# Engine choice for evacuating the attention accumulator from PSUM in the first attention layer

A Trainium2 kernel in Tile, reviewed for correctness before it was run.

## The reference

~~~python
import numpy as np
import jax
import jax.numpy as jnp
def _softmax(x, axis=-1):
    return jax.nn.softmax(x, axis=axis)
def _gelu(x):
    return jax.nn.gelu(x, approximate=True)
def _silu(x):
    return jax.nn.silu(x)
def _sigmoid(x):
    return jax.nn.sigmoid(x)
def _layernorm(x, axis=-1, eps=1e-05):
    m = jnp.mean(x, axis=axis, keepdims=True)
    v = jnp.var(x, axis=axis, keepdims=True)
    return (x - m) / jnp.sqrt(v + eps)
def _scatter_add(tgt, idx, src, axis=0):
    return tgt.at[idx].add(src)
def _segment_sum(src, seg, n):
    return jax.ops.segment_sum(src, seg, n)
kernel_name = 'mk_sandwich_d2_jaxref_r8_be8f3e'
def setup_inputs(seed: int=0):
    np.random.seed(seed)
    _w = jnp.asarray
    def _L0_attn_setup():
        import jax, jax.numpy as jnp
        import numpy as np
        B, T, D, H = (1, 512, 128, 16)
        DK = D // H
        SCALE = 1.0 / float(np.sqrt(DK))
        NEG = -1000000000.0
        key = jax.random.key(seed)
        k1, k2, k3 = jax.random.split(key, 3)
        x = jax.random.normal(k1, (B, T, D), dtype=jnp.float32)
        Wqkv = jax.random.normal(k2, (3 * D, D), dtype=jnp.float32) * 0.02
        Wout = jax.random.normal(k3, (D, D), dtype=jnp.float32) * 0.02
        return {'x': x, 'Wqkv': Wqkv, 'Wout': Wout}
    _L0_attn_in = _L0_attn_setup()
    def _L0_ffn_setup():
        import jax, jax.numpy as jnp
        import numpy as np
        B, T, C = (2, 256, 128)
        H, D = (16, 64)
        CR = 8
        R = C // CR
        ROPE = D // 2
        NOPE = D - ROPE
        E, K, I, S = (8, 2, 64, 1)
        THETA = 100000.0
        EPS = 1e-05
        def _rmsnorm(x, w):
            rms = jnp.sqrt(jnp.mean(x * x, axis=-1, keepdims=True) + EPS)
            return w * (x / rms)
        def _rope(xh):
            d = xh.shape[-1]
            t = jnp.arange(xh.shape[2], dtype=jnp.float32)
            freqs = 1.0 / THETA ** (jnp.arange(0, d, 2, dtype=jnp.float32) / d)
            ang = jnp.outer(t, freqs)
            cos, sin = (jnp.cos(ang), jnp.sin(ang))
            xr = xh.reshape(xh.shape[:-1] + (d // 2, 2))
            x0, x1 = (xr[..., 0], xr[..., 1])
            rot = jnp.stack([x0 * cos - x1 * sin, x0 * sin + x1 * cos], axis=-1)
            return rot.reshape(xh.shape)
        def _attention(x, Wq, Wkva, Wkvb, Wo):
            b, t, _ = x.shape
            q = (x @ Wq).reshape(b, t, H, D).transpose(0, 2, 1, 3)
            ckv = x @ Wkva
            kv_latent, k_rope = (ckv[:, :, :R], ckv[:, :, R:])
            kv = (kv_latent @ Wkvb).reshape(b, t, H, NOPE).transpose(0, 2, 1, 3)
            k_rope = jnp.broadcast_to(k_rope[:, None, :, :], (b, H, t, ROPE))
            q_nope, q_rope = (q[..., :NOPE], q[..., NOPE:])
            q = jnp.concatenate([q_nope, _rope(q_rope)], axis=-1)
            k = jnp.concatenate([kv, _rope(k_rope)], axis=-1)
            v = jnp.concatenate([kv, jnp.zeros_like(k_rope)], axis=-1)
            att = jnp.einsum('bhqd,bhkd->bhqk', q, k) / jnp.sqrt(jnp.float32(D))
            mask = jnp.tril(jnp.ones((t, t), dtype=bool))
            att = jnp.where(mask, att, jnp.float32(-jnp.inf))
            att = jax.nn.softmax(att, axis=-1)
            y = jnp.einsum('bhqk,bhkd->bhqd', att, v)
            y = y.transpose(0, 2, 1, 3).reshape(b, t, H * D)
            return y @ Wo
        def _experts(x_flat, Wg, Wu, Wd):
            g = jax.nn.silu(jnp.einsum('nc,eci->nei', x_flat, Wg))
            u = jnp.einsum('nc,eci->nei', x_flat, Wu)
            return jnp.einsum('nei,eic->nec', g * u, Wd)
        def _moe(x, Wgate, expert_bias, Wg, Wu, Wd, sWg, sWu, sWd):
            b, t, c = x.shape
            xf = x.reshape(-1, c)
            shared = jnp.mean(_experts(xf, sWg, sWu, sWd), axis=1)
            logits = xf @ Wgate + expert_bias
            probs = jax.nn.softmax(logits, axis=-1)
            topk_p, topk_i = jax.lax.top_k(probs, K)
            topk_p = topk_p / jnp.sum(topk_p, axis=-1, keepdims=True)
            comb = jnp.sum(jax.nn.one_hot(topk_i, E, dtype=xf.dtype) * topk_p[..., None], axis=1)
            routed = jnp.einsum('ne,nec->nc', comb, _experts(xf, Wg, Wu, Wd))
            return (shared + routed).reshape(b, t, c)
        key = jax.random.key(seed)
        ks = jax.random.split(key, 16)
        w = lambda k, shp: jax.random.normal(k, shp, dtype=jnp.float32) * 0.02
        return {'x': jax.random.normal(ks[0], (B, T, C), dtype=jnp.float32), 'w_ln1': jnp.ones((C,), jnp.float32), 'Wq': w(ks[1], (C, H * D)), 'Wkva': w(ks[2], (C, R + ROPE)), 'Wkvb': w(ks[3], (R, H * NOPE)), 'Wo': w(ks[4], (H * D, C)), 'w_ln2': jnp.ones((C,), jnp.float32), 'Wgate': w(ks[5], (C, E)), 'expert_bias': jnp.zeros((E,), jnp.float32), 'Wg': w(ks[6], (E, C, I)), 'Wu': w(ks[7], (E, C, I)), 'Wd': w(ks[8], (E, I, C)), 'sWg': w(ks[9], (S, C, I)), 'sWu': w(ks[10], (S, C, I)), 'sWd': w(ks[11], (S, I, C))}
    _L0_ffn_in = _L0_ffn_setup()
    def _L1_attn_setup():
        import jax, jax.numpy as jnp
        import numpy as np
        N_HEAD = 16
        key = jax.random.key(seed)
        k1, k2 = jax.random.split(key)
        B, T, C = (4, 256, 128)
        x = jax.random.normal(k1, (B, T, C), dtype=jnp.float32)
        w_qkv = jax.random.normal(k2, (C, 3 * C), dtype=jnp.float32) * (1.0 / np.sqrt(C))
        return {'x': x, 'w_qkv': w_qkv}
    _L1_attn_in = _L1_attn_setup()
    def _L1_ffn_setup():
        import jax, jax.numpy as jnp
        import numpy as np
        D_MODEL, D_FF, RANK = (128, 512, 32)
        B, S = (4, 512)
        key = jax.random.key(seed)
        ks = jax.random.split(key, 7)
        return {'x': jax.random.normal(ks[0], (B, S, D_MODEL), dtype=jnp.float32), 'U1': jax.random.normal(ks[1], (D_MODEL, RANK), dtype=jnp.float32) * 0.02, 'V1': jax.random.normal(ks[2], (RANK, D_FF), dtype=jnp.float32) * 0.02, 'b1': jnp.zeros((D_FF,), dtype=jnp.float32), 'U2': jax.random.normal(ks[3], (D_FF, RANK), dtype=jnp.float32) * 0.02, 'V2': jax.random.normal(ks[4], (RANK, D_MODEL), dtype=jnp.float32) * 0.02, 'b2': jnp.zeros((D_MODEL,), dtype=jnp.float32)}
    _L1_ffn_in = _L1_ffn_setup()
    _d = {'L0_attn_x': _L0_attn_in['x'], 'L0_attn_Wqkv': _L0_attn_in['Wqkv'], 'L0_attn_Wout': _L0_attn_in['Wout'], 'L0_ffn_w_ln1': _L0_ffn_in['w_ln1'], 'L0_ffn_Wq': _L0_ffn_in['Wq'], 'L0_ffn_Wkva': _L0_ffn_in['Wkva'], 'L0_ffn_Wkvb': _L0_ffn_in['Wkvb'], 'L0_ffn_Wo': _L0_ffn_in['Wo'], 'L0_ffn_w_ln2': _L0_ffn_in['w_ln2'], 'L0_ffn_Wgate': _L0_ffn_in['Wgate'], 'L0_ffn_expert_bias': _L0_ffn_in['expert_bias'], 'L0_ffn_Wg': _L0_ffn_in['Wg'], 'L0_ffn_Wu': _L0_ffn_in['Wu'], 'L0_ffn_Wd': _L0_ffn_in['Wd'], 'L0_ffn_sWg': _L0_ffn_in['sWg'], 'L0_ffn_sWu': _L0_ffn_in['sWu'], 'L0_ffn_sWd': _L0_ffn_in['sWd'], 'L1_attn_w_qkv': _L1_attn_in['w_qkv'], 'L1_ffn_U1': _L1_ffn_in['U1'], 'L1_ffn_V1': _L1_ffn_in['V1'], 'L1_ffn_b1': _L1_ffn_in['b1'], 'L1_ffn_U2': _L1_ffn_in['U2'], 'L1_ffn_V2': _L1_ffn_in['V2'], 'L1_ffn_b2': _L1_ffn_in['b2']}
    _x0 = _d['L0_attn_x']
    _d['L0_attn_x'] = jax.random.normal(jax.random.fold_in(jax.random.key(seed), 1), (4, 1024, 128), dtype=_x0.dtype)
    del _x0
    return _d
def reference(L0_attn_x, L0_attn_Wqkv, L0_attn_Wout, L0_ffn_w_ln1, L0_ffn_Wq, L0_ffn_Wkva, L0_ffn_Wkvb, L0_ffn_Wo, L0_ffn_w_ln2, L0_ffn_Wgate, L0_ffn_expert_bias, L0_ffn_Wg, L0_ffn_Wu, L0_ffn_Wd, L0_ffn_sWg, L0_ffn_sWu, L0_ffn_sWd, L1_attn_w_qkv, L1_ffn_U1, L1_ffn_V1, L1_ffn_b1, L1_ffn_U2, L1_ffn_V2, L1_ffn_b2):
    def _L0_attn_ref(x, Wqkv, Wout):
        import jax, jax.numpy as jnp
        import numpy as np
        B, T, D, H = (1, 512, 128, 16)
        DK = D // H
        SCALE = 1.0 / float(np.sqrt(DK))
        NEG = -1000000000.0
        b, t, d = x.shape
        qkv = jnp.einsum('btd,ed->bte', x, Wqkv)
        qkv = qkv.reshape(b, t, 3, H, DK).transpose(2, 0, 3, 1, 4)
        q, k, v = (qkv[0], qkv[1], qkv[2])
        scores = jnp.einsum('bhtd,bhsd->bhts', q, k) * SCALE
        scores = jnp.clip(scores, -10.0, 10.0)
        mask = jnp.triu(jnp.full((t, t), NEG, dtype=scores.dtype), k=1)
        scores = scores + mask[None, None, :, :]
        attn = jax.nn.softmax(scores, axis=-1)
        out = jnp.einsum('bhts,bhsd->bhtd', attn, v)
        out = out.transpose(0, 2, 1, 3).reshape(b, t, d)
        return jnp.einsum('btd,ed->bte', out, Wout)
    def _L0_ffn_ref(x, w_ln1, Wq, Wkva, Wkvb, Wo, w_ln2, Wgate, expert_bias, Wg, Wu, Wd, sWg, sWu, sWd):
        import jax, jax.numpy as jnp
        import numpy as np
        B, T, C = (2, 256, 128)
        H, D = (16, 64)
        CR = 8
        R = C // CR
        ROPE = D // 2
        NOPE = D - ROPE
        E, K, I, S = (8, 2, 64, 1)
        THETA = 100000.0
        EPS = 1e-05
        def _rmsnorm(x, w):
            rms = jnp.sqrt(jnp.mean(x * x, axis=-1, keepdims=True) + EPS)
            return w * (x / rms)
        def _rope(xh):
            d = xh.shape[-1]
            t = jnp.arange(xh.shape[2], dtype=jnp.float32)
            freqs = 1.0 / THETA ** (jnp.arange(0, d, 2, dtype=jnp.float32) / d)
            ang = jnp.outer(t, freqs)
            cos, sin = (jnp.cos(ang), jnp.sin(ang))
            xr = xh.reshape(xh.shape[:-1] + (d // 2, 2))
            x0, x1 = (xr[..., 0], xr[..., 1])
            rot = jnp.stack([x0 * cos - x1 * sin, x0 * sin + x1 * cos], axis=-1)
            return rot.reshape(xh.shape)
        def _attention(x, Wq, Wkva, Wkvb, Wo):
            b, t, _ = x.shape
            q = (x @ Wq).reshape(b, t, H, D).transpose(0, 2, 1, 3)
            ckv = x @ Wkva
            kv_latent, k_rope = (ckv[:, :, :R], ckv[:, :, R:])
            kv = (kv_latent @ Wkvb).reshape(b, t, H, NOPE).transpose(0, 2, 1, 3)
            k_rope = jnp.broadcast_to(k_rope[:, None, :, :], (b, H, t, ROPE))
            q_nope, q_rope = (q[..., :NOPE], q[..., NOPE:])
            q = jnp.concatenate([q_nope, _rope(q_rope)], axis=-1)
            k = jnp.concatenate([kv, _rope(k_rope)], axis=-1)
            v = jnp.concatenate([kv, jnp.zeros_like(k_rope)], axis=-1)
            att = jnp.einsum('bhqd,bhkd->bhqk', q, k) / jnp.sqrt(jnp.float32(D))
            mask = jnp.tril(jnp.ones((t, t), dtype=bool))
            att = jnp.where(mask, att, jnp.float32(-jnp.inf))
            att = jax.nn.softmax(att, axis=-1)
            y = jnp.einsum('bhqk,bhkd->bhqd', att, v)
            y = y.transpose(0, 2, 1, 3).reshape(b, t, H * D)
            return y @ Wo
        def _experts(x_flat, Wg, Wu, Wd):
            g = jax.nn.silu(jnp.einsum('nc,eci->nei', x_flat, Wg))
            u = jnp.einsum('nc,eci->nei', x_flat, Wu)
            return jnp.einsum('nei,eic->nec', g * u, Wd)
        def _moe(x, Wgate, expert_bias, Wg, Wu, Wd, sWg, sWu, sWd):
            b, t, c = x.shape
            xf = x.reshape(-1, c)
            shared = jnp.mean(_experts(xf, sWg, sWu, sWd), axis=1)
            logits = xf @ Wgate + expert_bias
            probs = jax.nn.softmax(logits, axis=-1)
            topk_p, topk_i = jax.lax.top_k(probs, K)
            topk_p = topk_p / jnp.sum(topk_p, axis=-1, keepdims=True)
            comb = jnp.sum(jax.nn.one_hot(topk_i, E, dtype=xf.dtype) * topk_p[..., None], axis=1)
            routed = jnp.einsum('ne,nec->nc', comb, _experts(xf, Wg, Wu, Wd))
            return (shared + routed).reshape(b, t, c)
        x = x + _attention(_rmsnorm(x, w_ln1), Wq, Wkva, Wkvb, Wo)
        residual = x
        xn = _rmsnorm(x, w_ln2)
        x_out = _moe(xn, Wgate, expert_bias, Wg, Wu, Wd, sWg, sWu, sWd)
        return residual + x_out
    def _L1_attn_ref(x, w_qkv):
        import jax, jax.numpy as jnp
        import numpy as np
        N_HEAD = 16
        B, T, C = x.shape
        H = N_HEAD
        D = C // H
        qkv = x @ w_qkv
        q, k, v = jnp.split(qkv, 3, axis=2)
        q = q.reshape(B, T, H, D).transpose(0, 2, 1, 3)
        k = k.reshape(B, T, H, D).transpose(0, 2, 1, 3)
        v = v.reshape(B, T, H, D).transpose(0, 2, 1, 3)
        scale = np.float32(1.0 / np.sqrt(D))
        att = jnp.einsum('bhqd,bhkd->bhqk', q, k) * scale
        causal = jnp.tril(jnp.ones((T, T), dtype=bool))
        att = jnp.where(causal, att, -jnp.inf)
        att = jax.nn.softmax(att, axis=-1)
        out = jnp.einsum('bhqk,bhkd->bhqd', att, v)
        return out.transpose(0, 2, 1, 3).reshape(B, T, C)
    def _L1_ffn_ref(x, U1, V1, b1, U2, V2, b2):
        import jax, jax.numpy as jnp
        import numpy as np
        D_MODEL, D_FF, RANK = (128, 512, 32)
        B, S = (4, 512)
        P = jnp.einsum('bsd,dr->bsr', x, U1)
        H = jax.nn.gelu(jnp.einsum('bsr,rf->bsf', P, V1) + b1)
        Q = jnp.einsum('bsf,fr->bsr', H, U2)
        return jnp.einsum('bsr,rd->bsd', Q, V2) + b2
    x = L0_attn_x
    x = x + _layernorm(_L0_attn_ref(_layernorm(x, axis=-1), L0_attn_Wqkv, L0_attn_Wout), axis=-1)
    x = x + _layernorm(_L0_ffn_ref(_layernorm(x, axis=-1), L0_ffn_w_ln1, L0_ffn_Wq, L0_ffn_Wkva, L0_ffn_Wkvb, L0_ffn_Wo, L0_ffn_w_ln2, L0_ffn_Wgate, L0_ffn_expert_bias, L0_ffn_Wg, L0_ffn_Wu, L0_ffn_Wd, L0_ffn_sWg, L0_ffn_sWu, L0_ffn_sWd), axis=-1)
    x = x + _layernorm(_L1_attn_ref(_layernorm(x, axis=-1), L1_attn_w_qkv), axis=-1)
    x = x + _layernorm(_L1_ffn_ref(_layernorm(x, axis=-1), L1_ffn_U1, L1_ffn_V1, L1_ffn_b1, L1_ffn_U2, L1_ffn_V2, L1_ffn_b2), axis=-1)
    return x
_drawn_inputs = setup_inputs
def setup_inputs(seed=0):
    import zlib
    import numpy as np
    out = dict(_drawn_inputs(seed))
    spreads = {'L0_ffn_w_ln1': (1.0, 0.6),
     'L0_ffn_w_ln2': (1.0, 0.6),
     'L0_ffn_expert_bias': (0.0, 0.8),
     'L1_ffn_b1': (0.0, 0.8),
     'L1_ffn_b2': (0.0, 0.331)}
    factors = {'L0_ffn_Wq': 8.0,
     'L0_ffn_Wkva': 8.0,
     'L0_ffn_Wkvb': 8.0,
     'L0_ffn_Wo': 8.0,
     'L0_ffn_Wgate': 8.0,
     'L0_ffn_Wg': 8.0,
     'L0_ffn_Wu': 8.0,
     'L0_ffn_Wd': 8.0,
     'L0_ffn_sWg': 8.0,
     'L0_ffn_sWu': 8.0,
     'L0_ffn_sWd': 8.0,
     'L1_ffn_U1': 8.0,
     'L1_ffn_V1': 8.0,
     'L1_ffn_U2': 5.726,
     'L1_ffn_V2': 6.014}
    for name, (base, spread) in spreads.items():
        noise = np.random.default_rng([zlib.crc32(name.encode()), seed]).standard_normal(out[name].shape)
        drawn = base * np.exp(spread * noise) if base else spread * noise
        out[name] = jnp.asarray(drawn.astype(out[name].dtype))
    for name, factor in factors.items():
        out[name] = (out[name] * factor).astype(out[name].dtype)
    return out
~~~

## The kernel before

This version passed the check below.

Parts that the change does not touch are left out, as marked.

~~~python
import math
from collections import deque
from contextlib import ExitStack
import concourse.bass as bass
import concourse.tile as tile
from concourse import mybir
from concourse._compat import with_exitstack
from concourse.masks import make_identity
F32 = mybir.dt.float32
AF = mybir.ActivationFunctionType
ALU = mybir.AluOpType
AX = mybir.AxisListType
PSUM = bass.MemoryType.PSUM
P = 128
B, T, D = 4, 1024, 128
NT = T // P
H = 16
NG = 4
DK = 8
EPS = 1e-5
E, I = 8, 64
R = 16
NEG = -1e30
LEAST = -3e38
LIGHT, SPARE, RING = range(3)
class Task:
# ... lines 27 to 36 left out
    def piece(self, step=0):
# ... lines 38 to 40 left out
        if said is None:
            self.done = True
            return
        self.kind, wait = said if isinstance(said, tuple) else (said, 1 if before else 0)
        self.ready = step + wait
    def finish(self):
# ... lines 47 to 53 left out
class Metered:
    def __init__(self, engine, name, owed):
        self.engine, self.name, self.owed = engine, name, owed
    def __getattr__(self, op):
# ... lines 58 to 60 left out
        def counted(*args, **kw):
            if self.name == "PE":
                moving = args[1] if op == "transpose" else kw["rhs"]
                weights = args[1] if op == "transpose" else kw["lhsT"]
                rows, cols = (-(-n // 32) / 4 for n in (weights.shape[0], free_size(weights)))
                n = 128 if op == "transpose" else 2 * free_size(moving)
                self.owed["PE"] += 0.833 * n * rows * cols
            elif self.name in self.owed:
                n = max(free_size(x) for x in (*args, *kw.values()) if hasattr(x, "shape"))
                self.owed[self.name] += 190 + n * (0.82 if self.name == "ACT" else 0.45 if op == "tensor_scalar" else 1.04)
            return call(*args, **kw)
        return counted
# ... lines 73 to 86 left out
def sandwich(ctx: ExitStack, tc: tile.TileContext, a: dict, out: bass.AP):
    nc = MeteredCore(tc.nc)
    ET = mybir.EngineType
    ctx.enter_context(tc.manual_schedule(engines={ET.PE, ET.Activation, ET.DVE, ET.Pool, ET.SP}))
    const = ctx.enter_context(tc.tile_pool(name="const", bufs=1))
    pool1 = ctx.enter_context(tc.tile_pool(name="pool1", bufs=1))
    pool2 = ctx.enter_context(tc.tile_pool(name="pool2", bufs=2))
    pool3 = ctx.enter_context(tc.tile_pool(name="pool3", bufs=3))
    pool4 = ctx.enter_context(tc.tile_pool(name="pool4", bufs=4))
    pool6 = ctx.enter_context(tc.tile_pool(name="pool6", bufs=6))
    ps_s = ctx.enter_context(tc.tile_pool(name="ps_s", bufs=3, space=PSUM))
    ps_av = ctx.enter_context(tc.tile_pool(name="ps_av", bufs=1, space=PSUM))
    ps_m = ctx.enter_context(tc.tile_pool(name="ps_m", bufs=1, space=PSUM))
    def ctile(shape, name):
        return const.tile(shape, F32, tag=name, name=name)
# ... lines 102 to 105 left out
    def mtile(name):
        return ps_m.tile([P, 512], F32, tag="m", name=name)
    def rtile(name):
        return ps_s.tile([P, 2, 512], F32, tag="s", name=name)
# ... lines 110 to 115 left out
    wqkv_n = pool2.tile([P, 4, D], F32, tag="ta", name="wqkv_n")
# ... lines 117 to 121 left out
    stage = pool1.tile([P, 5 * 512], F32, tag="h", name="stage")
# ... lines 123 to 175 left out
    for s in range(4):
        nc.tensor.transpose(psw[:, s * P : (s + 1) * P], wqkv_n[:, s, :], ident)
    nc.scalar.copy(w1.rearrange("p s e -> p (s e)"), psw)
    cmask = ctile([P, P], "cmask")
    one_row2 = ctile([P, 1], "one_row2")
# ... lines 181 to 201 left out
    def prepare_weights():
# ... lines 203 to 225 left out
        blocks = pool1.tile([P, NG, 4, R], F32, tag="attT", name="blocks")
# ... lines 227 to 234 left out
        wqn_T = pool1.tile([P, NG, P], F32, tag="y1", name="wqn_T")
        wqn = pool2.tile([P, NG, P], F32, tag="ta", name="wqn")
# ... lines 237 to 268 left out
    def stats(src, mv, ts=range(NT)):
        for i in ts:
            yield LIGHT, 0 if i > ts[0] else 1
            st = pool3.tile([P, 6], F32, tag="st", name="st")
            nc.vector.bn_stats(st, src[:, i, :])
            nc.vector.bn_aggr(mv[:, i, :], st)
    def new_stats():
        return pool4.tile([P, NT, 2], F32, tag="mv", name="mv")
    def inv_root(v, tag="rs", ts=range(NT)):
        rs = pool4.tile([P, NT], F32, tag=tag, name="rs")
# ... lines 279 to 282 left out
    def scaled(dst, src, rs, mean=None, on_act=True, ts=range(NT)):
        for i in ts:
            yield LIGHT, 0 if i > ts[0] else 2
            if i == ts[0] and mean is not None and on_act:
                nb = pool4.tile([P, NT], F32, tag="nb", name="nb")
# ... lines 288 to 292 left out
            elif mean is None:
                nc.scalar.activation(o, x, AF.Copy, scale=r)
            else:
                nc.scalar.activation(o, x, AF.Identity, bias=nb[:, i : i + 1], scale=r)
    def normed(dst, src, on_act=True, ts=range(NT)):
# ... lines 298 to 301 left out
    def add_normed(b, y, on_act=True, cs=range(2), tag="xm"):
        yield LIGHT
        t = pool1.tile([P, NT, D], F32, tag=tag, name="ynorm")
# ... lines 305 to 309 left out
    def transposed(dst, srcs, weight=None):
# ... lines 311 to 314 left out
        if weight is None:
            nc.scalar.copy(dst, flat)
        else:
            nc.scalar.activation(dst, flat, AF.Copy, scale=weight)
    def tiles(t):
        return [t[:, i, :] for i in range(NT)]
    def new_xT(name, tag="xT"):
        return pool2.tile([P, T], F32, tag=tag, name=name)
    def normed_transposed(b, xT, tag, on_act=True):
        yield LIGHT
        xn = pool1.tile([P, NT, D], F32, tag=tag, name="xn")
# ... lines 326 to 334 left out
    def project(packed, w, xT, copy):
        yield RING, 1
        t = pool2.tile([P, T], F32, tag=f"packed{len(packed)}", name="packed")
        packed.append(t)
        copy(t, product(w, xT, "ps_p"))
    def spread8(n, packed, g):
        t = strips[n % 3]
# ... lines 342 to 346 left out
        return t
    def values8(v, xT, w, copy):
        yield RING
        ps = rtile("ps_v")
        for i in range(NT):
# ... lines 352 to 354 left out
            )
        copy(
            by_head(v, slice(0, NT))[:, :, :, 0:DK],
            ps.rearrange("p c (t h d) -> p (c t) h d", t=4, h=H),
# ... lines 359 to 361 left out
    def negated_rows(mx, h, places):
        yield LIGHT
        neg = pool2.tile([P, 4, 4], F32, tag="neg", name="neg")
# ... lines 365 to 368 left out
        nT = pool2.tile([16, P], F32, tag="nT", name="nT")
        nc.scalar.copy(nT, ps[0:16, 0:P])
        for q in range(4):
            at, j = slice((4 * h + q) * P, (4 * h + q + 1) * P), 4 * q
# ... lines 373 to 386 left out
    def to_tokens(num, dst, width):
        ps = mtile("ps_a")
        for i in range(4):
            nc.tensor.transpose(ps[:, i * P : (i + 1) * P], num[:, i * P : (i + 1) * P], ident)
        ps4 = ps.rearrange("p (i j r) -> p i j r", i=4, j=4)
        rec = pool2.tile([P, 4, 4], F32, tag="rec3", name="rec3")
# ... lines 393 to 400 left out
    class First:
        width, has_max, scale, pieces = DK, False, float(1.0 / math.sqrt(DK)), (21, 21)
        def __init__(self, b):
            self.b = b
# ... lines 405 to 430 left out
        def result(self, g, h):
            if g == 0 and h == 0:
                self.att = pool2.tile([P, NT, D], F32, tag="y", name="att1")
            return self.att[:, 4 * h : 4 * h + 4, 32 * g : 32 * g + 32]
        def tail(self):
            b = self.b
            yield RING
            attT = pool1.tile([P, T], F32, tag="attT", name="att1T")
# ... lines 439 to 441 left out
            y = pool1.tile([P, NT, D], F32, tag="y1", name="y1")
# ... lines 443 to 450 left out
    def roped(dst, w, xT):
        n = w.shape[1]
        rb = pool1.tile([P, T], F32, tag="rb", name="rb")
        nc.scalar.copy(rb[0:n], product(w, xT, "pa"))
        for o in range(2):
            nc.sync.dma_start(out=swapped[o:n:2, :], in_=rb[1 - o : n : 2, :])
# ... lines 457 to 462 left out
    class Second:
        width, has_max, scale, pieces = R, True, 0.125, (21, 75)
        def __init__(self, b):
            self.b = b
        def take_in(self):
# ... lines 468 to 471 left out
            mv = self.mv = pool3.tile([P, NT, 2], F32, tag="mv2", name="mv2")
# ... lines 473 to 475 left out
            ms = pool2.tile([P, NT], F32, tag="ms", name="ms")
# ... lines 477 to 481 left out
            xr = pool1.tile([P, NT, D], F32, tag="xn", name="xr")
# ... lines 483 to 487 left out
            self.v = pool2.tile([P, NT, 32], F32, tag="v2", name="v2l")
# ... lines 489 to 491 left out
            for kt in range(NT):
# ... lines 493 to 495 left out
                )
            nc.scalar.copy(self.v[:, :, 0:R], ps[:, 0 : NT * R].rearrange("p (t c) -> p t c", t=NT))
        def prepare(self, g, n):
            if g == 0:
                yield RING
                self.kT = pool2.tile([P, T], F32, tag="packed0", name="kT2")
# ... lines 502 to 504 left out
                rp = pool2.tile([P, T], F32, tag="packed1", name="rpk")
# ... lines 506 to 509 left out
            if g % 2 == 0:
                yield RING
                lat = self.lat = pool1.tile([P, T], F32, tag="lat", name="lat")
                nc.scalar.copy(lat, product(w2l[:, 4 * g : 4 * g + 8].rearrange("p h r -> p (h r)"), self.xT, "ps_l"))
            yield RING, 1
            rp = pool2.tile([P, T], F32, tag="packed1", name="rp")
# ... lines 516 to 537 left out
        def result(self, g, h):
            if g == 0 and h == 0:
                self.att = [pool2.tile([P, 4, H * R], F32, tag="y", name=f"att2{c}") for c in range(2)]
            return self.att[h][:, :, 64 * g : 64 * g + 64]
        def tail(self):
            b = self.b
            yield LIGHT
            x2 = pool1.tile([P, NT, D], F32, tag="y1", name="x2")
# ... lines 546 to 549 left out
            for c in range(2):
                yield RING
                attT = pool1.tile([P, 2, 512], F32, tag="attT", name="attT2")
# ... lines 553 to 561 left out
            ms = pool2.tile([P, NT], F32, tag="ms", name="ms")
# ... lines 563 to 565 left out
            xr = pool1.tile([P, NT, D], F32, tag="xm", name="xr2")
            yield from scaled(xr, x2, rs)
            yield RING, 1
            xT = pool1.tile([P, T], F32, tag="xT4", name="xTe")
# ... lines 570 to 572 left out
            h = pool1.tile([P, 5, 512], F32, tag="h", name="h")
            def gated(h, ps):
                th = pool2.tile([P, 512], F32, tag="ta", name="th")
                nc.scalar.activation(th, ps[:, 0, :], AF.Tanh, scale=0.5)
                sg = pool2.tile([P, 512], F32, tag="tb", name="sg")
# ... lines 578 to 624 left out
    def gates(xT, combT):
# ... lines 626 to 631 left out
        g8 = lambda name: pool1.tile([P, NT, E], F32, tag=name, name=name)
        g1 = lambda name: pool1.tile([P, NT], F32, tag=name, name=name)
# ... lines 634 to 654 left out
        gt = pool2.tile([P, NT, E, E], F32, tag="ta", name="gt")
        eq = pool2.tile([P, NT, E, E], F32, tag="tb", name="eq")
# ... lines 657 to 672 left out
        comb = pool1.tile([P, NT, 5, E], F32, tag="comb", name="comb")
        nc.vector.tensor_tensor(
            comb, kept.unsqueeze(2).to_broadcast([P, NT, 5, E]),
            rtwo.unsqueeze(2).unsqueeze(3).to_broadcast([P, NT, 5, E]), ALU.mult,
        )
        yield (RING, 1)
        ps = rtile("ps_ct")
        for i in range(NT):
            nc.tensor.transpose(
                ps[0 : 5 * E, i // 4, (i % 4) * P : (i % 4 + 1) * P], comb[:, i].rearrange("p c e -> p (c e)"), ident
            )
        for c in range(2):
            combT.append(pool2.tile([P, 512], F32, tag="pT", name="combT")[0 : 5 * E])
            nc.scalar.copy(combT[c], ps[0 : 5 * E, c, :])
    class Third:
        width, has_max, scale, pieces = DK, True, float(1.0 / math.sqrt(DK)), (21, 74)
        def __init__(self, b):
            self.b = b
            self.att_free = False
        def take_in(self):
            self.unit = {}
            self.xT = new_xT("xT3")
            yield from normed_transposed(self.b, self.xT, "xn")
            self.packed = []
            for s in range(2):
                yield from project(self.packed, w3[:, s], self.xT, nc.scalar.copy)
            self.v = vs[self.b % 2]
            yield from values8(self.v, self.xT, w3[:, 2], nc.scalar.copy)
        def prepare(self, g, n):
            yield LIGHT
            if n < 2 * B * NG + 3:
                clear(strips[n % 3])
            assert step_now[0] >= strips_free(n)
            t = spread8(n, self.packed, g)
            for j in range(4):
                nc.sync.dma_start(
                    out=t[32 * j + DK : 32 * j + DK + 1, 0].rearrange("o (q c) -> o q c", q=NT),
                    in_=no_max[j : j + 1].unsqueeze(1).to_broadcast([1, NT, P]),
                )
            self.unit[g] = t
        def rows(self, g, pp, jj):
            t = self.unit[g]
            r = slice(32 * (2 * pp + jj), 32 * (2 * pp + jj) + 32)
            return t[r, 0], t[r, 1]
        def values(self, g, kt, j):
            return head8(self.v, kt, 4 * g + j)
        def clip(self, o):
            pass
        def negate(self, g, h, mx):
            return negated_rows(mx, h, [self.unit[g][DK:P:32, 0]])
        def result(self, g, h):
            if g == 0 and h == 0:
                self.y = pool2.tile([P, NT, D], F32, tag="y", name="y3")
            return self.y[:, 4 * h : 4 * h + 4, 32 * g : 32 * g + 32]
        def tail(self, cs=range(2), beside=False):
            xm, xt, y1 = ("xn", "lat", "attT") if beside else ("xm", "xT4", "y1")
            b, ts = self.b, range(4 * cs[0], 4 * cs[-1] + 4)
            yield from add_normed(b, self.y, cs=cs, tag=xm)
            self.att_free = 1 in cs
            yield LIGHT
            xn = pool1.tile([P, NT, D], F32, tag=xm, name="xn4")
            yield from normed(xn, xs[b], ts=ts)
            yield RING, 1
            xT = pool1.tile([P, T], F32, tag=xt, name="xT4")
            transposed(xT[:, 512 * cs[0] : 512 * cs[-1] + 512], [xn[:, i, :] for i in ts])
            y = pool1.tile([P, NT, D], F32, tag=y1, name="y4")
            for c in cs:
                yield SPARE, 1
                ps = mtile("ps_r")
                w = u1.rearrange("p k r -> p (k r)")
                nc.tensor.matmul(ps[0:64, :], lhsT=w, rhs=xT[:, 512 * c : 512 * c + 512], start=True, stop=True)
                pT = pool2.tile([P, 512], F32, tag="pT", name="pT")
                nc.scalar.copy(pT[0:64], ps[0:64, :])
                for f in range(0, 4, 2):
                    yield RING, 1
                    if beside:
                        pair = pool2.tile([P, T], F32, tag=f"packed{f // 2}", name="h4")
                        h = [*h, pair[:, 0:512], pair[:, 512:T]] if f else [pair[:, 0:512], pair[:, 512:T]]
                        squares = pool1.tile([P, T], F32, tag="rb", name="sq")
                    elif f == 0:
                        h4 = pool1.tile([P, 5, 512], F32, tag="h", name="h4")
                        h = [h4[:, i, :] for i in range(4)]
                    ph = rtile("ph")
                    kept = []
                    for k in range(2):
                        r = slice(32 * k, 32 * k + 32)
                        w = v1[r, (f + k) * P : (f + k + 1) * P]
                        nc.tensor.matmul(ph[:, k, :], lhsT=w, rhs=pT[r], start=True, stop=True)
                    for k in range(2):
                        xb = pool2.tile([P, 512], F32, tag="num" if beside else "ta", name="xb")
                        nc.scalar.activation(xb, ph[:, k, :], AF.Identity, bias=b1[:, f + k : f + k + 1])
                        if beside:
                            sq = squares[:, 512 * k : 512 * k + 512]
                        else:
                            sq = pool2.tile([P, 512], F32, tag="tb", name="sq")
                        nc.scalar.activation(sq, ph[:, k, :], AF.Square, bias=b1[:, f + k : f + k + 1])
                        nc.gpsimd.tensor_scalar(sq, sq, 0.044715, 1.0, ALU.mult, ALU.add)
                        nc.gpsimd.tensor_tensor(sq, sq, xb, ALU.mult)
                        kept.append((sq, xb))
                    for k, (sq, xb) in enumerate(kept):
                        yield LIGHT, 2 * (1 - k)
                        nc.scalar.activation(sq, sq, AF.Tanh, scale=math.sqrt(2.0 / math.pi))
                        nc.vector.scalar_tensor_tensor(h[f + k], sq, 1.0, xb, ALU.add, ALU.mult)
                yield SPARE, 1
                pq = mtile("pq")
                for f in range(4):
                    r = slice(32 * f, 32 * f + 32)
                    nc.tensor.matmul(
                        pq[r, :], lhsT=u2[:, f, :], rhs=h[f], start=True, stop=True, tile_position=(0, 32 * f)
                    )
                qT = pool2.tile([P, 512], F32, tag="pT", name="qT4")
                nc.scalar.copy(qT, pq)
                yield SPARE, 1
                po = mtile("po")
                for i in range(4):
                    tok = slice(i * P, (i + 1) * P)
                    nc.tensor.matmul(po[:, tok], lhsT=qT[:, tok], rhs=v2, start=True, stop=True)
                nc.vector.tensor_tensor(
                    y[:, 4 * c : 4 * c + 4, :], po.rearrange("p (i e) -> p i e", i=4),
                    b2.unsqueeze(1).to_broadcast([P, 4, D]), ALU.add,
                )
            yield from add_normed(b, y, cs=cs, tag=xm)
            t = slice(ts[0], ts[-1] + 1)
            nc.sync.dma_start(out=out[b].rearrange("(n p) d -> p n d", p=P)[:, t], in_=xs[b][:, t])
    LEAD = 23
    EASY, LATE = 60, -6
    BEHIND = 1500
    def ahead(u):
        return (58, 53) if u.width == R else (48, 34) if u.has_max else (40, 10)
    layers = [[L(b) for b in range(B)] for L in (First, Second, Third)]
    units = [(layer[b], g) for layer in layers for b in range(B) for g in range(NG)]
    stages = [u for layer in layers for u in layer]
    inputs = [Task(u.take_in(), u.pieces[0]) for u in stages]
    prep = [Task(u.prepare(g, n), (9, 4, 5, 4)[g] if u.width == R else 1) for n, (u, g) in enumerate(units)]
    tails = [None] * len(stages)
    urgent, behind = deque(), deque()
    behind.append((150, Task(prepare_weights(), 7)))
    negated = {}
    def need_tail(k):
        while tails[k] is None or not tails[k].done:
            behind.popleft()[1].finish()
    def need_free(k):
        while not stages[k].att_free:
            behind[0][1].look(step_now[0])
            behind[0][1].piece(step_now[0])
            if behind[0][1].done:
                behind.popleft()
    def need_prep(n):
        for i in range(n + 1):
            if not prep[i].done:
                need_input(i // NG)
                prep[i].finish()
    def need_input(k):
        for i in range(k + 1):
            if not inputs[i].done:
                if i >= B:
                    need_tail(i - B)
                inputs[i].finish()
    def max_tiles(n):
        mx = {}
        for h in range(2):
            for c in range(h + 1):
                for qt in range(4 * h, 4 * h + 4)[:: -1 if c == h else 1]:
                    for pp in (1, 0):
                        yield n, h, qt, c, pp, mx
    def max_step(n, h, qt, c, pp, mx):
        u, g = units[n]
        need_prep(n)
        if h not in mx:
            mx[h] = pool2.tile([P, 4, 2, 2, h + 1], F32, tag=f"mx{h}", name="mx")
        w = min(512, (qt + 1) * P - 512 * c)
        ps = ps_s.tile([P, 2, 512], F32, tag="s", name="ps_q")
        for jj in range(2):
            q, k = u.rows(g, pp, jj)
            nc.tensor.matmul(
                ps[:, jj, 0:w], lhsT=q[:, qt * P : (qt + 1) * P], rhs=k[:, 512 * c : 512 * c + w],
                start=True, stop=True,
            )
        if c == h:
            diag = ps[:, :, w - P : w]
            nc.vector.tensor_tensor(diag, diag, cmask.unsqueeze(1).to_broadcast([P, 2, P]), ALU.add)
        nc.vector.tensor_reduce(mx[h][:, qt - 4 * h, pp, :, c], ps[:, :, 0:w], AX.X, ALU.max)
        if qt == 4 * h and c == h and pp == 0:
            negated[n, h] = Task(u.negate(g, h, mx[h]))
            urgent.append(negated[n, h])
    def after(task, gen):
        yield LIGHT, 2
        task.finish()
        yield from gen
    def products(n, h, kt, state, pts, q0):
        u, g = units[n]
        last = 4 * h + 3
        if kt == 0:
            state["acc"] = ps_av.tile([P, 512], F32, tag="av", name="av")
        acc = state["acc"]
        for j in range(4):
            nc.tensor.matmul(
                acc[32 * j : 32 * j + 32, q0:512], lhsT=u.values(g, kt, j), rhs=pts[j // 2][:, j % 2, q0:512],
                start=kt == 0, stop=kt == last, tile_position=(0, 32 * j),
            )
        if kt == last:
            num = pool2.tile([P, 512], F32, tag="num", name="num")
            nc.scalar.copy(num, acc)
            def back():
                yield SPARE, 2
                to_tokens(num, u.result(g, h), u.width)
            k = n // NG
            if g == 0 and h == 0 and k > 0:
                if u.width == R or stages[k - 1].width == R:
                    need_free(k - 1)
                elif k > 1:
                    need_free(k - 2)
            urgent.append(Task(back()))
            halves = k == len(stages) - 1
            if g == NG - 1 and (h == 1 or halves):
                gen, left = (u.tail((h,), h == 1), 37) if halves else (u.tail(), u.pieces[1])
                tails[k] = Task(after(urgent[-1], gen), left)
                behind.append((min(24 * NG * (k + 2) - 6, 24 * len(units)), tails[k]))
    def scores(n, h, kt, pps):
        u, g = units[n]
        q0 = max(0, kt * P - 512 * h)
        tiles = [ps_s.tile([P, 2, 512], F32, tag="s", name="ps_k") for pp in pps]
        for pp, ps in zip(pps, tiles):
            for jj in range(2):
                q, k = u.rows(g, pp, jj)
                nc.tensor.matmul(
                    ps[:, jj, q0:512], lhsT=k[:, kt * P : (kt + 1) * P], rhs=q[:, 512 * h + q0 : 512 * h + 512],
                    start=True, stop=True,
                )
        return tiles, q0
    def weigh(n, h, kt, ps, q0):
        u, g = units[n]
        pt = pool6.tile([P, 2, 512], F32, tag="pt", name="pt")
        nc.scalar.activation(pt[:, :, q0:512], ps[:, :, q0:512], AF.Exp, scale=u.scale)
        u.clip(pt[:, :, q0:512])
        if kt >= 4 * h:
            nc.gpsimd.affine_select(
                out=pt[:, :, q0 : q0 + P], in_=pt[:, :, q0 : q0 + P], compare_op=ALU.is_ge, fill=0.0, base=0,
                pattern=[[0, 2], [1, P]], channel_multiplier=-1,
            )
        return pt
    def pick(at, taken):
        step_now[0] = at
        fits = lambda t: t.look(at) not in taken and t.ready <= at and not t.done
        while urgent and urgent[0].done:
            urgent.popleft()
        for t in urgent:
            if not t.done and fits(t):
                return t
        found = []
        i = next((i for i, t in enumerate(prep) if not t.done), None)
        if i is not None and inputs[i // NG].done and at >= 24 * i - ahead(units[i][0])[0]:
            found.append((24 * i - ahead(units[i][0])[1], prep[i]))
        k = next((k for k, t in enumerate(inputs) if not t.done), None)
        if k is not None and at >= 24 * NG * (k - 1) and (k < B or tails[k - B] and tails[k - B].done):
            found.append((24 * NG * k - ahead(stages[k])[0], inputs[k]))
        while behind and behind[0][1].done:
            behind.popleft()
        if behind:
            before, late = 0, math.inf
            for due, t in behind:
                before += t.left if t is not behind[0][1] else 0
                late = min(late, due - 1.6 * before)
            found.append((late, behind[0][1]))
        found = [(due - at - 1.6 * t.left, n, t) for n, (due, t) in enumerate(found) if fits(t)]
        slack, _, t = min(found, default=(math.inf, 0, None))
        return t if slack < EASY and (slack < LATE or nc.behind() < BEHIND) else None
    def other_work(at, light=4):
        taken = set()
        nc.pass_step()
        while t := pick(at, taken):
            if t.kind == LIGHT:
                light -= 1
                if not light:
                    taken.add(LIGHT)
            else:
                taken.add(t.kind)
            t.piece(at)
    maxima = deque(
        (24 * n + i, m) for n in range(len(units)) if units[n][0].has_max for i, m in enumerate(max_tiles(n))
    )
    waiting = deque()
    def next_products(keep):
        if len(waiting) > keep:
            products(*waiting.popleft())
    at = 0
    for n, (u, g) in enumerate(units):
        need_prep(n)
        for h in range(2):
            if u.has_max and not negated[n, h].done:
                negated[n, h].finish()
            state = {}
            for kt in range(4 * h + 4):
                if not u.has_max:
                    (a0, a1), q0 = scores(n, h, kt, (0, 1))
                    pts = [weigh(n, h, kt, ps, q0) for ps in (a0, a1)]
                    next_products(1)
                    for _ in range(2):
                        at += 1
                        if maxima and maxima[0][0] <= at + LEAD:
                            max_step(*maxima.popleft()[1])
                else:
                    pts = []
                    for pp in range(2):
                        (ps,), q0 = scores(n, h, kt, (pp,))
                        pts.append(weigh(n, h, kt, ps, q0))
                        at += 1
                        if maxima and maxima[0][0] <= at + LEAD:
                            max_step(*maxima.popleft()[1])
                        if pp == 0 and u.width != R:
                            next_products(0)
                    if u.width == R:
                        next_products(0)
                other_work(at)
                waiting.append((n, h, kt, state, pts, q0))
    while waiting:
        products(*waiting.popleft())
    for t in urgent:
        t.finish()
    while behind:
        for due, t in list(behind):
            t.piece()
            if t.done:
                behind.remove((due, t))
_INS = [
    "L0_attn_x", "L0_attn_Wqkv", "L0_attn_Wout", "L0_ffn_w_ln1", "L0_ffn_Wq", "L0_ffn_Wkva", "L0_ffn_Wkvb",
    "L0_ffn_Wo", "L0_ffn_w_ln2", "L0_ffn_Wgate", "L0_ffn_expert_bias", "L0_ffn_Wg", "L0_ffn_Wu", "L0_ffn_Wd",
    "L0_ffn_sWg", "L0_ffn_sWu", "L0_ffn_sWd", "L1_attn_w_qkv", "L1_ffn_U1", "L1_ffn_V1", "L1_ffn_b1",
    "L1_ffn_U2", "L1_ffn_V2", "L1_ffn_b2",
]
def _rope_tables(np):
    freqs = np.float32(1.0) / np.float32(100000.0) ** (np.arange(0, 32, 2, dtype=np.float32) / np.float32(32))
    ang = np.outer(freqs, np.arange(T, dtype=np.float32)).astype(np.float32)
    cos, sin = np.ones((2, 64, T), np.float32), np.zeros((2, 64, T), np.float32)
    for o in range(2):
        cos[:, 32 + o :: 2] = np.cos(ang)
        sin[:, 32 + o :: 2] = np.sin(ang) if o else -np.sin(ang)
    return cos.reshape(P, T), sin.reshape(P, T)
def kernel(**inputs):
    import numpy as np
    import concourse.bacc as bacc
    from concourse.bass_utils import run_bass_kernel_spmd
    nc = bacc.Bacc("TRN2", target_bir_lowering=False, num_devices=1)
    given = {n: np.ascontiguousarray(inputs[n]) for n in _INS}
    given["rope_cos"], given["rope_sin"] = _rope_tables(np)
    arrays, aps = {}, {}
    for name, v in given.items():
        arrays[f"in_{name}_dram"] = v
        aps[name] = nc.dram_tensor(
            f"in_{name}_dram", v.shape, mybir.dt.from_np(v.dtype), kind="ExternalInput"
        ).ap()
    out = nc.dram_tensor("out_0_dram", (B, T, D), F32, kind="ExternalOutput").ap()
    with tile.TileContext(nc) as tc:
        sandwich(tc, aps, out)
    r = run_bass_kernel_spmd(nc, [arrays], core_ids=[0])
    return r.results[0]["out_0_dram"]
~~~

## The change

The end of each group of attention products copies the PSUM accumulator `acc` into the SBUF tile `num`, which is later transposed back to tokens. In the first layer no row maxima are computed, so ScalarE carries the exponentials while VectorE has more room. The copy therefore goes to VectorE for stages without `has_max` and stays on ScalarE for the other two layers, where VectorE does the max reductions.

~~~diff
--- before.py
+++ after.py
@@ -871,9 +871,9 @@
                 start=kt == 0, stop=kt == last, tile_position=(0, 32 * j),
             )
         if kt == last:
             num = pool2.tile([P, 512], F32, tag="num", name="num")
-            nc.scalar.copy(num, acc)
+            (nc.scalar.copy if u.has_max else nc.vector.tensor_copy)(num, acc)
             def back():
                 yield SPARE, 2
                 to_tokens(num, u.result(g, h), u.width)
             k = n // NG
~~~

## The check

The check is the build for the chip, then a run in the instruction-level simulator with its race detector on. The run must end, and the outputs must be finite and agree with the reference within bounds. The ways it can end:

A. it passes
B. a data race: two accesses to the same memory (SBUF, PSUM or DRAM) that nothing orders, a PSUM bank conflict among them
C. a semaphore race: a wait that different increments can meet, or an increment or clear that is not ordered with a wait and can change what the wait sees
D. deadlock or hang: instructions wait on each other for ever, whether the build finds the cycle, the simulator stops, or the run times out
E. NaN or inf turns up in an output or on the way
F. wrong values: finite, but they differ from the reference by more than the check allows
G. a read of memory that was never written or still holds another tile's data, or an access out of bounds
H. the build refuses the kernel: no space, an operand or instruction that the hardware rules do not allow, or a check of the builder such as low-precision accumulation
I. the chip stops the program with an error

## The review, before the run

**What moves.** Only `First` has `has_max = False`. That gives 16 units of two halves, so 32 copies of [128, 512] fp32 go from the ScalarE queue to the VectorE queue. `Second` and `Third` keep `nc.scalar.copy`.

**Operand legality and numerics.** VectorE may read PSUM, and the Trainium skill's "PSUM — Partial Sum Buffer" allows any dtype at an element-aligned address. The destination is SBUF, both sides are fp32, and there is one tensor input, so no quadrant rule applies. `tensor_copy(num, acc)` has the same (destination, source) order as `copy`. An fp32 copy does not round, so the values are unchanged.

**`acc` (ps_av, one slot).** PE writes it over `kt` in four column groups, with `start=kt == 0`. At `kt` = 0 and `h` = 0 or 1, `q0` = max(0, −512h) = 0, so all 512 columns are written before the copy reads them. The copy follows the `kt == last` matmuls in program order. The next `acc` is first written by PE at the next half's `kt == 0`, after the copy has been emitted. Both edges run through tracked tiles, so the semaphores follow the new engine. PE and VectorE cannot meet in this bank.

**`num` (pool2, two slots).** VectorE writes it, and the PE transposes in `to_tokens` read it. First-layer halves last 8 and 16 steps. `back()` yields `SPARE, 2`, and `pick` serves `urgent` before looking at `nc.behind()`. Each reader is therefore emitted before a third `num` is wanted. The other user of the tag, `xb` under `beside`, belongs to the last stage's second tail.

**Deadlock from in-order queues.** All five engines follow program order. The moved copy waits only for earlier PE matmuls and for earlier readers of the `num` slot. The ring `s` (three slots) is safe: `scores` takes two tiles whose predecessors already have their exponential or reduction emitted. At the boundary to `Second`, `max_step` reductions and these copies share VectorE. Each again waits only on earlier code, so no cycle forms.

**Changed metering: the place that deserves the least trust.** `Metered` charges ScalarE 190 + 512·0.82 ≈ 610 per copy. VectorE, if it is a key of `owed`, costs 190 + 512·1.04 ≈ 722. `nc.behind()` feeds `pick`, so input, prep and tail pieces may land on other steps. That could disturb slot order or fire an assert, and part of this code is not shown.
- Preps open at `24 * i - ahead(...)[0]`. For `First` this is 24n − 40 = 24(n−2) + 8, after unit n−3 ends at 24(n−2). The bound does not depend on load, and a forced `need_prep` comes later still. `strips_free` is not shown, but its step gate is unaffected.
- Tag `y` (two slots) is protected by `need_free(k - 1)` or `need_free(k - 2)` before `back` is queued, whatever the load.
- `behind` is worked from its head, so `prepare_weights` and the tails that share `attT` and `y1` stay serial until the final loop.
- `need_tail` and `need_input` force the order of stages. `inputs[k]` waits for `tails[k - B]`, so `prepare_weights` is also complete before `Second` reads its weights.
- The final loop interleaves tails. Stage 10's tail would share `xm`, `xT4` and `y1` with the first half of stage 11. Its due step is 1146 of 1152, and `slack < LATE` overrides the load test. First-layer load is long past by then, so the change hardly reaches this point.

**Other reads.** No new unwritten bytes are read, and no shape or index changes. The lambda-free call passes through `counted` with two positional operands that have shapes.

The remaining doubt is a hidden slot conflict exposed by a shifted schedule. The visible guards are written to hold under any load.

Chances: A 91%, B 1%, C 1%, D 4%, E 0.5%, F 0.5%, G 0.5%, H 1%, I 0.5%.

Forecast: A

## The result

The version passed the check.

## An earlier try

An earlier version of this change deadlocked:

~~~text
DeadlockException: Deadlock detected!
Tile xn4_18939 (needed by I-18991, InstActivation from kernel.py::71) is waiting for a slot of tag 'xm' of pool 'pool1' (bufs=1); all of that tag's slots are held by ynorm_18908.
If the tiles on a line above must be live at the same time, raise bufs= for their tag or give some of them another tag.
  line 1025, in kernel: with tile.TileContext(nc) as tc:
~~~

From that version to this one:

~~~diff
--- before.py
+++ after.py
@@ -866,19 +866,19 @@
             state["acc"] = ps_av.tile([P, 512], F32, tag="av", name="av")
         acc = state["acc"]
         for j in range(4):
             nc.tensor.matmul(
                 acc[32 * j : 32 * j + 32, q0:512], lhsT=u.values(g, kt, j), rhs=pts[j // 2][:, j % 2, q0:512],
                 start=kt == 0, stop=kt == last, tile_position=(0, 32 * j),
             )
         if kt == last:
             num = pool2.tile([P, 512], F32, tag="num", name="num")
-            nc.scalar.copy(num, acc)
+            (nc.scalar.copy if u.has_max else nc.vector.tensor_copy)(num, acc)
             def back():
                 yield SPARE, 2
                 to_tokens(num, u.result(g, h), u.width)
             k = n // NG
             if g == 0 and h == 0 and k > 0:
                 if u.width == R or stages[k - 1].width == R:
                     need_free(k - 1)
                 elif k > 1:
                     need_free(k - 2)
@@ -931,19 +931,19 @@
         if behind:
             before, late = 0, math.inf
             for due, t in behind:
                 before += t.left if t is not behind[0][1] else 0
                 late = min(late, due - 1.6 * before)
             found.append((late, behind[0][1]))
         found = [(due - at - 1.6 * t.left, n, t) for n, (due, t) in enumerate(found) if fits(t)]
         slack, _, t = min(found, default=(math.inf, 0, None))
         return t if slack < EASY and (slack < LATE or nc.behind() < BEHIND) else None
-    def other_work(at, light=2):
+    def other_work(at, light=4):
         taken = set()
         nc.pass_step()
         while t := pick(at, taken):
             if t.kind == LIGHT:
                 light -= 1
                 if not light:
                     taken.add(LIGHT)
             else:
                 taken.add(t.kind)
~~~

## Why

**The moved instruction.** `First` alone sets `has_max` false. Its 4 stages × 4 groups × 2 halves give 32 copies that now run on VectorE. Both engines may read PSUM and write SBUF, and the copy is fp32 to fp32 with the same operand order, so no value changes. Choosing `nc.gpsimd.tensor_copy` would have been illegal: the Trainium skill's "PSUM — Partial Sum Buffer" says GpSimd cannot touch PSUM (not run here).

**`acc`.** PE writes it in `products`, and the copy stands in code after the `kt == last` matmuls. At `kt == 0`, `q0` is 0 in both halves, so all 512 columns are written before the read. The next `acc` takes the single `ps_av` slot at a later `kt == 0`, after the copy in code. The dependencies follow the tile, whichever engine reads it.

**`num`.** It has two slots. `to_tokens` reads it from `back`, which waits two steps and is served first from `urgent`. A first-layer half lasts 8 or 16 steps, so the reader is in the PE stream well before a third `num` is written. A `back` delayed past two further halves would put a VectorE copy ahead of the transposes it needs (not run).

**The schedule.** This is the fragile part, because `Metered` charges engines and `nc.behind()` steers `pick`. The earlier try decides here. By the two diffs it is the old kernel with `light=2` and the copy still on ScalarE. So its deadlock came from pacing alone, not from the engine choice.

Its message names an `xn4` that waits for tag `xm`, held by `ynorm_18908`. The holder has the lower tile number and already has the slot, so its first write comes earlier in code. The waiter is a ScalarE activation. Within one `Third.tail`, the opening `add_normed` ends before `xn4` is made, and the closing one begins after `xn4` is used. So two tails must have been open together.

`pick`, `need_tail` and `need_free` all work `behind` from its head. Only the final loop, `for due, t in list(behind): t.piece()`, interleaves tails. There, stage 10's tail and stage 11's first half both use `xm`; stage 11's second half uses `xn`. The likely cycle is that the activation on `xn4` waits for the other tail's `ynorm`, whose remaining uses come later in code and depend on work queued behind that activation. Which tail owned which tile is not shown.

The numbers fit. Stage 10's tail is queued just after step 1057 and is due at 1146. It starts with slack 1146 − 1058 − 1.6·74 ≈ −30, so the load test is bypassed until the tail catches up to `LATE`. Until then the waits, the tasks served before it and the per-call caps limit it, since `fits` still tests `taken`. There are 48 `other_work` calls left: at most 96 LIGHT pieces with `light=2` and 192 with `light=4`. Of the 74 declared pieces, 11 printed yields are RING or SPARE, which leaves about 63 LIGHT. These compete with `negate` and `prepare` pieces and sit behind waits. With `light=4` the build found no cycle.

**Not settled.** No printed line forbids two `xm` tails in the final loop. The pass shows that this schedule avoids a fatal interleaving. It does not show by what margin, nor whether the two tails overlap harmlessly. The meter's decay and the body of `add_normed` are left out of the printed code, so the shift caused by the 32 recharged copies cannot be counted.

## On a chip

By the skill's "PSUM — Partial Sum Buffer", a collision of two engines in one bank and quadrant is an error on the chip, so the moved read depends on the same generated waits there as in the simulator. Whether the move saves time on a chip rests on nothing shown.

## The review in hindsight

The forecast was right. What decided it was following `acc` and `num` through the new engine, then asking whether the changed charge could reorder tasks that share one slot. The review also picked out the pair that matters, stage 10's tail and the first half of stage 11 on `xm`, and saw that tails stay serial only "until the final loop".

There is one real flaw. The review closed that suspicion with "`slack < LATE` overrides the load test" and ended with "The visible guards are written to hold under any load." The override lifts only the `nc.behind()` test. The cap in `other_work` (`light -= 1`, then `taken.add(LIGHT)`) and the wait in `t.ready <= at` still hold a late tail back, and the final loop has no guard for the `xm` pair. The earlier try deadlocked on tag `xm` with only the cap lowered. The sounder argument, half of which the review gave in "First-layer load is long past by then", was that this change leaves the cap alone and recharges only first-layer copies, with the rest marked as a matter of timing.

## What to carry to other kernels

When a kernel builds its instruction order from a cost meter and per-step quotas, treat a changed quota or engine charge as a change of program order. List the single-slot tags that two tasks can hold at once, and find the line that keeps those tasks apart; if it is only a due date, count the pieces against the calls left under the quota. For a PSUM evacuation moved between ScalarE and VectorE, check that the old reader's edges carry over: after the last matmul, before the next first write, and before the destination slot is used again.
